# A change to a kernel

A Trainium2 kernel in raw Bass. Each change is traced through the code before it is run; then its result is given, and at the end why.

## The inputs

From the reference program:

~~~python
kernel_name = 'mk_conv_attn_hybrid_d2_conv_nchw512_r2_d289b2'
~~~

The reference program's inputs, by name, type and shape:

~~~text
x: float32 [8, 256, 32, 32]
L0_conv_norm_w: float32 [256]
L0_conv_norm_b: float32 [256]
L0_conv_qkv_w: float32 [768, 256]
L0_conv_qkv_b: float32 [768]
L0_conv_proj_w: float32 [256, 256]
L0_conv_proj_b: float32 [256]
L1_attn_W_K: float32 [256, 256]
L1_attn_b_K: float32 [256]
L1_attn_W_Q: float32 [256, 256]
L1_attn_b_Q: float32 [256]
L1_attn_W_V: float32 [256, 256]
L1_attn_b_V: float32 [256]
L1_attn_W_O: float32 [256, 256]
L1_attn_b_O: float32 [256]
L1_ffn_expert_sel: float32 [32, 256]
L1_ffn_keys: float32 [32, 256, 64]
L1_ffn_values: float32 [32, 64, 256]
~~~

## The kernel

This version passes the check below. Parts that the changes do not touch are left out, as marked.

~~~python
from contextlib import ExitStack
import numpy as np
import concourse.bass as bass
from concourse import mybir
ACT = mybir.ActivationFunctionType
ALU = mybir.AluOpType
AX_X = mybir.AxisListType.X
F32 = mybir.dt.float32
F32R = mybir.dt.float32r
BF16 = mybir.dt.bfloat16
P = 128
HALF = 512
HEADS_PER_GROUP = 4
MASKED = -1.0e30
def spread(main, side):
    out, done = [], 0
    for n, step in enumerate(main):
        out.append(step)
        upto = len(side) * (n + 1) // len(main)
        out += side[done:upto]
        done = upto
    return out
def rows_later(steps, by=2):
    out, held = [], []
    for s in steps:
        if s[0] == "row":
            held.append([s, by])
            continue
        out.append(s)
        for h in held:
            h[1] -= 1
        out += [h[0] for h in held if h[1] == 0]
        held = [h for h in held if h[1] > 0]
    return out + [h[0] for h in held]
class Steps:
    def __init__(self, tiles, halves, channel_tiles, expert_tiles):
        self.tiles, self.halves, self.groups, self.experts = tiles, halves, channel_tiles, expert_tiles
    def qk(self, st, g, halves=None):
        out = []
        for hf in range(self.halves) if halves is None else halves:
            out += [("qk", st, g, "q", hf), ("qk", st, g, "k", hf), ("stack", st, g, hf)]
        return out
    def v(self, st):
        return [("v", st, n) for n in range(self.tiles // 2)]
    def top(self, st, g, hf):
        per_half = self.tiles // self.halves
        key_halves = range(hf + 1) if st else range(self.halves)
        out = []
        for pr in range(HEADS_PER_GROUP // 2):
            for i in range(per_half * hf, per_half * (hf + 1)):
                out += [("top", st, g, pr, i, kh) for kh in key_halves]
            out += [("peak", st, g, pr, hf)] if len(key_halves) > 1 else []
            out += [("row", st, g, pr, hf)]
        return out
    def mix(self, st, g, hf, wide):
        last = self.tiles // self.halves * (hf + 1) if st else self.tiles
        return [("mix", st, g, hf, k, wide) for k in range(last)]
    def out(self, st, hf):
        return [("out", st, hf, ct) for ct in range(self.groups)]
    def first(self):
        return [("stats",), ("gn",), ("split", 0), ("split", 1)] + self.qk(0, 0) + self.v(0)[:2]
    def experts_of(self, tops):
        ups = [("up", hf, j) for hf in range(self.halves) for j in range(self.experts)]
        steps = spread(ups, tops) if tops else ups
        at = steps.index(("up", 0, self.experts - 1)) + 1
        behind = at + 2 if tops else at
        return steps[:at] + [("lower", 0)] + steps[at:behind] + [("down", 0)] + steps[behind:] + [("lower", 1)]
    def batch(self, experts):
        tops = rows_later(self.top(0, 0, 0) + self.top(0, 0, 1) + self.top(0, 1, 0) + self.top(0, 1, 1))
        if experts:
            steps = self.qk(0, 1, [0]) + [("logits",)] + self.v(0)[2:] + self.qk(0, 1, [1]) + [("inputs",)]
            steps += tops[:3] + [("turn",)] + tops[3:10] + self.experts_of(tops[10:])
        else:
            steps = self.v(0)[2:] + self.qk(0, 1) + tops
        a, b, c, d = (self.mix(0, g, hf, True) for hf in (0, 1) for g in (0, 1))
        steps += ([("down", 1)] if experts else []) + a + b[:1] + [("norm", 0, 0, 0), b[1], ("div", 0, 0, 0), b[2], ("fin", 0, 0, 0)] + b[3:]
        steps += c[:1] + [("norm", 0, 1, 0), c[1], ("div", 0, 1, 0), c[2], ("fin", 0, 1, 0), c[3]] + self.out(0, 0)
        steps += [c[4], ("lna", 0, 0), c[5], ("lnb", 0, 0), c[6], c[7], ("parts", 0)]
        steps += d[:1] + [("norm", 0, 0, 1), d[1]] + self.qk(1, 0, [0]) + [("div", 0, 0, 1), d[2], ("fin", 0, 0, 1)]
        t = rows_later(self.top(1, 0, 0))
        steps += d[3:5] + spread(d[5:8] + self.v(1)[:2], t)
        e, f, g, h = (self.mix(1, g, hf, hf == g) for hf in (0, 1) for g in (0, 1))
        t = rows_later(self.top(1, 1, 0))
        steps += e[:1] + [("norm", 0, 1, 1)] + self.qk(1, 1, [0]) + [("div", 0, 1, 1), e[1], e[2], ("fin", 0, 1, 1)]
        steps += [e[3]] + t[:3] + self.out(0, 1) + t[3:8] + [("lna", 0, 1)] + t[8:]
        steps += f[:1] + [("norm", 1, 0, 0), ("lnb", 0, 1), f[1], f[2], ("parts", 1), ("div", 1, 0, 0)]
        steps += self.qk(1, 0, [1]) + [("fin", 1, 0, 0)] + self.v(1)[2:]
        steps += spread([f[3]] + self.qk(1, 1, [1]), rows_later(self.top(1, 0, 1)))
        m = [g[1], ("div", 1, 1, 0), g[2], ("fin", 1, 1, 0)] + g[3:]
        t = rows_later(self.top(1, 1, 1))
        steps += g[:1] + [("norm", 1, 1, 0)] + spread(m[:-1], t[:-1]) + [m[-1], t[-1]]
        steps += h[:1] + [("norm", 1, 0, 1), h[1], ("div", 1, 0, 1), h[2], ("fin", 1, 0, 1), ("stats",), h[3]]
        steps += self.out(1, 0) + [("gn",), h[4], ("lna", 1, 0), h[5], ("split", 0), ("lnb", 1, 0), h[6], h[7]]
        steps += [("norm", 1, 1, 1), ("div", 1, 1, 1)] + self.qk(0, 0, [0]) + [("fin", 1, 1, 1)] + self.v(0)[:2]
        steps += self.out(1, 1)
        steps += [("split", 1), ("lna", 1, 1)] + self.qk(0, 0, [1]) + [("lnb", 1, 1)]
        return steps
    def last(self):
        return [("logits",), ("inputs",), ("turn",)] + self.experts_of([]) + [("down", 1)]
LINKS = {"stats": 3, "gn": 8, "div": 2, "lna": 1, "lnb": 5, "logits": 5}
N_CONSTS = 15
def added_up(s):
    return s[1] == 0 and s[4] < 7
def events(steps):
    kinds = {}
    def add(kind, key):
        kinds.setdefault(kind, {})[key] = len(kinds.get(kind, {})) + 1
    turn = {"one": 0, "two": 0}
    def use(bank, key):
        add(f"{bank}{turn[bank] % 2}", key)
        turn[bank] += 1
    for s in steps:
        kind = s[0]
        add(kind, s)
        if kind in ("gn", "qk", "v", "out", "lna", "lnb", "logits", "turn", "up"):
            use("one", s)
        if kind == "mix":
            for n in range(2 if s[5] else HEADS_PER_GROUP):
                use("two" if s[5] else "one", s + (n,))
        if kind in ("top", "row"):
            use("two", s)
        if kind in ("norm", "down"):
            add("acc", s)
        if kind == "mix" and added_up(s):
            add("add", s)
        if kind in ("split", "parts", "inputs"):
            add("acts", s)
        if kind == "stack":
            add(f"stacks{s[2]}{s[3]}", s[:3])
        for n in range(LINKS.get(kind, 0)):
            add("link", s + (n,))
    return kinds
def kernel_body(nc: bass.Bass, x, mats, vecs, norm_wb, sel_t, experts, out, w_dram):
    B, C, T = x.shape
    E = sel_t.shape[2]
    H = experts.shape[0] * P // E
    CT = C // P
    NH = T // HALF
    TT = T // P
    PH = HALF // P
    G = HEADS_PER_GROUP
    HD = P // G
    MID = 3 * HD
    ET = E * H // P
    EPT = P // H
    RING = 4
    SCALE = float(HD) ** -0.5
    NORM_GROUP = C // 32
    STACK = 16 * 3
    assert NH == 2 and ET * NH % RING == 0 and 4 * C == T
    plan = Steps(TT, NH, CT, ET)
    SECTIONS = {"first": plan.first(), "head": plan.batch(False), "body": plan.batch(True), "last": plan.last()}
    EVENTS = {name: events(steps) for name, steps in SECTIONS.items()}
    BEFORE = {"first": [], "head": ["first"], "body": ["first", "head"], "last": ["first", "head"]}
    class Section:
        def __init__(self, name, it=None):
            self.name, self.it = name, it
            self.steps, self.no = SECTIONS[name], EVENTS[name]
        def total(self, name, kind):
            return len(EVENTS[name].get(kind, {}))
        def value(self, kind, n, each=1):
            n += sum(self.total(b, kind) for b in BEFORE[self.name])
            if self.name == "body":
                return ((self.it - 1) * self.total("body", kind) + n) * each
            if self.name == "last":
                return ((B - 1) * self.total("body", kind) + n) * each
            return n * each
        def any(self, kind, n):
            value = n + sum(self.total(b, kind) for b in BEFORE[self.name])
            return value + ((B - 1) * self.total("body", kind) if self.name == "last" else 0) > 0
        def bank(self, u):
            return next((b, self.no[b][u]) for b in ("one0", "one1", "two0", "two1") if u in self.no.get(b, {}))
    def cols(st, i, kh):
        return min(HALF, P * (i + 1) - HALF * kh) if st else HALF
    def stacked_pairs(j):
        hi_hi, hi_lo, lo_hi = slice(0, 4, 2), slice(0, 4, 3), slice(1, 3, 1)
        return (hi_lo, hi_hi, lo_hi) if j % 2 else (hi_hi, hi_lo, lo_hi)
    def first(st, hf, k):
        return max(0, P * (k - PH * hf)) if st else 0
    def last_tile(st, hf):
        return (PH * (hf + 1) if st else TT) - 1
    def last_mix(sec, s):
        _, st, g, hf = s
        return next(m for m in sec.no["mix"] if m[1:5] == (st, g, hf, last_tile(st, hf)))
    def half(hf):
        return slice(HALF * hf, HALF * hf + HALF)
    with ExitStack() as ctx:
        def sb(name, shape, dt=F32):
            return ctx.enter_context(nc.sbuf_tensor(name, shape, dt))
        def sem(name):
            return ctx.enter_context(nc.semaphore(name))
# ... lines 192 to 214 left out
        probs = sb("probs", [P, 2, G, HALF])
# ... lines 216 to 238 left out
        ps_two = ctx.enter_context(nc.psum_tensor("ps_two", [P, 2, T], F32))
        ps_one = ctx.enter_context(nc.psum_tensor("ps_one", [P, 2, HALF], F32))
        ps_acc = ctx.enter_context(nc.psum_tensor("ps_acc", [P, 2, HALF], F32))
# ... lines 242 to 268 left out
        row_ready = sem("row_ready")
        mixed = sem("mixed")
        added = sem("added")
        acc_read = sem("acc_read")
        out_read = sem("out_read")
# ... lines 274 to 289 left out
        def f(ap):
            return ap.bitcast(F32)
        def run(eng, emit):
            emit(Section("first"), None)
            emit(Section("head"), 0)
            with eng.Fori(1, B) as it:
                emit(Section("body", it), it)
            emit(Section("last"), B)
        block = ctx.enter_context(nc.Block())
        @block.sync
        def _(sp):
# ... lines 301 to 306 left out
            def emit(sec, it):
                def hold(semaphore, kind, n, each=1):
                    sp.wait_ge(semaphore, sec.value(kind, n, each))
                    sp.sem_inc(passed, 1)
                def read(u):
                    b, n = sec.bank(u)
                    hold(bank_read[b], b, n)
                for s in sec.steps:
                    if s[0] == "stack":
# ... lines 316 to 318 left out
                        if st:
                            hold(acc_read, "acc", sec.no["acc"][("norm", 0, g, NH - 1)])
                        elif g == 0 and sec.name != "first":
                            hold(acc_read, "acc", sec.no["acc"][("norm", 1, g, NH - 1)])
                        elif sec.name == "body":
                            hold(acc_read, "acc", 0)
# ... lines 325 to 334 left out
                    if s[0] == "turn":
                        read(s)
                        for i in range(TT):
                            sp.dma_start(w_dram[:, P * i:P * i + P],
                                         w_turn[E * (i % PH):E * (i % PH) + E, i // PH, :]).then_inc(gates_out, 16)
                    if s[0] == "down":
                        hf = s[1]
                        hold(acc_read, "acc", sec.no["acc"][s])
                        where = out[B - 1:B] if sec.name == "last" else out[bass.ds(it - 1, 1)]
                        sp.dma_start(where.rearrange("a (k p) t -> p (a k) t", p=P)[:, :, half(hf)],
                                     x_res[:, :, half(hf)]).then_inc(stored[hf], 16)
            run(sp, emit)
            last = Section("last")
            sp.wait_ge(gates_out, last.value("turn", 1, 16 * TT))
            for hf in range(NH):
                sp.wait_ge(stored[hf], last.value("turn", 1, 16))
        @block.gpsimd
        def _(pool):
# ... lines 353 to 376 left out
            def emit(sec, it):
                def hold(semaphore, kind, n, each=1):
                    pool.wait_ge(semaphore, sec.value(kind, n, each))
                    pool.sem_inc(passed_too, 1)
                def load_expert(m):
                    pool.dma_start(expert_sb[:, m % RING, :], experts[m % ET]).then_inc(expert_in[m % RING], 16)
                def load_gates(m):
                    hf, j = divmod(m, ET)
                    row = w_dram[EPT * j:EPT * j + EPT, half(hf)]
                    pool.dma_start(gate_bc[:, m % RING, :],
                                   bass.AP(row.tensor, row.offset, [[T, EPT], [0, H], [1, HALF]])
                                   ).then_inc(gate_in[m % RING], 16)
                def lower(m, upper_parts, parts, c, lowered):
                    pool.wait_ge(upper_parts, sec.value("up", m + 1))
                    pool.tensor_tensor(parts[:, 2 + m % 2, :], expert_sb[:, m % RING, c:c + C],
                                       f(parts[:, m % 2, :]), ALU.subtract).then_inc(lowered, 1)
                for s in sec.steps:
# ... lines 394 to 407 left out
                    if s[0] == "up":
# ... lines 409 to 412 left out
                        if m + RING < NH * ET:
                            hold(vals_down, "up", m + 1)
                            load_expert(m + RING)
                        if 1 <= m and m - 1 + RING < NH * ET:
                            b, n = sec.bank(("up",) + divmod(m - 1, ET))
                            hold(bank_read[b], b, n)
# ... lines 419 to 421 left out
        def _(pe):
            def split(acc, lhs, rhs, start, stop):
                (lh, ll), (rh, rl) = lhs, rhs
                pe.matmul(acc, lh, rh, start=start, stop=False)
                pe.matmul(acc, lh, rl, start=False, stop=False)
                return pe.matmul(acc, ll, rh, start=False, stop=stop)
            def parts(m, k, lo, hi):
                return w_hi[:, m, k, lo:hi], w_lo[:, m, k, lo:hi]
            def expert(both, m, n):
                return both[:, m % 2, P * n:P * n + P], both[:, 2 + m % 2, P * n:P * n + P]
            def acts(k, lo, hi):
                return act_hi[:, k, lo:hi], act_lo[:, k, lo:hi]
            def emit(sec, it):
                def bank(u):
                    b, n = sec.bank(u)
                    if sec.any(b, n - 1):
                        pe.wait_ge(bank_read[b], sec.value(b, n - 1))
                    return (ps_one if b[:3] == "one" else ps_two)[:, int(b[3]), :]
                def filled(mm, u):
                    mm.then_inc(bank_full[sec.bank(u)[0]], 1)
                def read(u):
                    b, n = sec.bank(u)
                    pe.wait_ge(bank_read[b], sec.value(b, n))
                def times_values(s):
                    _, st, g, hf, k, wide = s
                    a = first(st, hf, k)
                    n = 2 if wide else G
                    read(s + (n - 2,))
                    read(s + (n - 1,))
                    if k == 0:
                        if g == 0:
                            pe.wait_ge(v_ready, sec.value("v", sec.no["v"][("v", st, (last_tile(st, hf) - 1) // 2)]))
                        if sec.any("acc", sec.no["acc"][("norm", st, g, hf)] - 1):
                            pe.wait_ge(acc_read, sec.value("acc", sec.no["acc"][("norm", st, g, hf)] - 1))
                        if sec.any("norm", sec.no["norm"][("norm", st, g, hf)] - 1):
                            pe.wait_ge(out_read, sec.value("norm", sec.no["norm"][("norm", st, g, hf)] - 1))
                    for j in range(G):
                        c = P * g + HD * j
                        mm = pe.matmul(ps_acc[HD * j:HD * j + HD, 0, a:HALF], v_sb[:, k, c:c + HD],
                                       probs[:, sec.no["mix"][s] % 2, j, a:HALF],
                                       start=(k == 0), stop=(k == last_tile(st, hf)))
                    if added_up(s):
                        mm.then_inc(mixed, 1)
                def sums(s):
                    _, st, g, hf, k, wide = s
                    a = first(st, hf, k)
                    last = k == last_tile(st, hf)
                    for j in range(G):
                        mm = pe.matmul(ps_acc[HD * j:HD * j + HD, 1, a:HALF], ones32[:],
                                       probs[:, sec.no["mix"][s] % 2, j, a:HALF],
                                       start=(k == 0 or st == 0), stop=last and st == 1)
                    if st == 0:
                        pe.wait_ge(added, sec.value("add", sec.no["add"][("mix", st, g, hf, k - 1, wide)]))
                        for j in range(G):
                            mm = pe.matmul(ps_acc[HD * j:HD * j + HD, 1, :], ones32[:], psums[:, j, :],
                                           start=False, stop=True)
                    mm.then_inc(mixed, 1)
                def times_down(hf, j):
                    m = hf * ET + j
                    pe.wait_ge(gated_down, sec.value("up", m + 1))
                    pe.wait_ge(vals_down, sec.value("up", m + 1))
                    if j == 0:
                        pe.wait_ge(acc_read, sec.value("acc", sec.no["acc"][("down", hf)] - 1))
                    for ct in range(CT):
                        mm = split(ps_acc[:, ct, :], expert(vals_parts, m, ct), (gated_hi[:, m % 2, :], gated_lo[:, m % 2, :]),
                                   j == 0, j == ET - 1)
                    mm.then_inc(downed, 1)
                for s in sec.steps:
                    kind = s[0]
                    if kind == "gn":
                        pe.wait_ge(gn_stats, sec.value("gn", sec.no["gn"][s]))
                        filled(pe.matmul(bank(s)[:, 0:2 * CT], block_w[:],
                                         small[:, 0, :, :].rearrange("p k s -> p (k s)"),
                                         start=True, stop=True), s)
                    elif kind == "qk":
                        _, st, g, w, hf = s
                        key = ("parts", hf) if st else ("split", hf)
                        if g == 0:
                            pe.wait_ge(acts_lo, sec.value("acts", sec.no["acts"][key]))
                        acc = bank(s)
                        m = 4 * st + "qk".index(w)
                        for k in range(CT):
                            mm = split(acc, parts(m, k, P * g, P * g + P),
                                       acts(k, HALF * hf, HALF * hf + HALF), k == 0, k == CT - 1)
                        filled(mm, s)
                    elif kind == "v":
# ... lines 508 to 515 left out
                    elif kind == "top":
                        _, st, g, pr, i, kh = s
                        heads = (2 * pr, 2 * pr + 1)
                        if i % PH == 0 and kh == 0:
                            for hf in [i // PH] if st else range(NH) if i == 0 else []:
                                n = sec.no[f"stacks{g}{hf}"][("stack", st, g)] if st or g else 0
                                for j in heads:
                                    pe.wait_ge(stacked[g][hf][j], sec.value(f"stacks{g}{hf}", n, STACK))
                        acc = bank(s)
                        n_keys = cols(st, i, kh)
                        diag = st == 1 and i // PH == kh
                        for e, j in enumerate(heads):
                            rows = slice(HD * e, HD * e + HD)
# ... lines 529 to 534 left out
                    elif kind == "row":
# ... lines 536 to 547 left out
                        filled(mm, s)
                    elif kind == "mix":
                        _, st, g, hf, k, wide = s
                        if k == 0:
                            pe.wait_ge(row_ready, sec.value("row", sec.no["row"][("row", st, g, G // 2 - 1, hf)]))
                        a = first(st, hf, k)
                        diag = st == 1 and k >= PH * hf
                        per = 2 if wide else 1
                        for n in range(G // per):
                            if n == 2 and k > 0:
                                times_values(("mix", st, g, hf, k - 1, wide))
                            u = s + (n,)
                            acc = bank(u)
# ... lines 561 to 568 left out
                        if k > 0:
                            if wide:
                                times_values(("mix", st, g, hf, k - 1, wide))
                            if not added_up(("mix", st, g, hf, k - 1, wide)):
                                sums(("mix", st, g, hf, k - 1, wide))
                    elif kind == "norm":
                        _, st, g, hf = s
                        times_values(last_mix(sec, s))
                        sums(last_mix(sec, s))
                    elif kind == "out":
                        _, st, hf, ct = s
                        pe.wait_ge(att_lo, sec.value("fin", sec.no["fin"][("fin", st, CT - 1, hf)]))
                        acc = bank(s)
                        for k in range(CT):
# ... lines 583 to 615 left out
                    elif kind == "up":
# ... lines 617 to 625 left out
                        if j > 1:
                            times_down(hf, j - 2)
                    elif kind == "down":
                        times_down(s[1], ET - 2)
                        times_down(s[1], ET - 1)
            pe.wait_ge(consts, N_CONSTS)
            pe.wait_ge(fills, 2)
            pe.wait_ge(weights_hi, 1)
            pe.wait_ge(weights_lo, 1)
            run(pe, emit)
        @block.scalar
        def _(act):
            act.preload_act_table_set("natural_log_exp_and_others")
            staged = probs[:, :, :, :].rearrange("p a g t -> p (a g t)")
            act.wait_ge(weights_in, 64)
            act.copy(w_hi[:, :, :, :].rearrange("p m k c -> p (m k c)"), staged).then_inc(weights_hi, 1)
            act.wait_ge(weights_lo, 1)
            def emit(sec, it):
                def full(u):
                    b, n = sec.bank(u)
                    act.wait_ge(bank_full[b], sec.value(b, n))
                    return (ps_one if b[:3] == "one" else ps_two)[:, int(b[3]), :]
                def read(u):
                    b, n = sec.bank(u)
                    act.wait_ge(bank_read[b], sec.value(b, n))
                def done(ins, u):
                    ins.then_inc(bank_read[sec.bank(u)[0]], 1)
                def logarithms():
                    return sec.value("gn", gn_seen) + sec.value("lnb", lnb_seen) + sec.value("div", div_seen)
                def inverse_root(out_, var, ready):
                    act.activation(out_, var, ACT.Ln).then_inc(logged, 1)
                    act.wait_ge(logged, logarithms())
                    act.activation(out_, out_, ACT.Exp, scale=-0.5).then_inc(ready, 1)
                def upper_keys(m):
                    r = m % RING
                    act.wait_ge(expert_in[r], (sec.value("turn", 0) * (NH * ET // RING) + m // RING + 1) * 16)
                    act.copy(keys_parts[:, m % 2, :], expert_sb[:, r, 0:C]).then_inc(keys_up, 1)
                gn_seen = lnb_seen = div_seen = 0
                adds_seen = []
                for s in sec.steps:
                    kind = s[0]
                    if kind == "gn":
                        gn_seen += 1
                        act.wait_ge(gn_var, sec.value("gn", gn_seen))
                        inverse_root(small[:, 5, :, 0], small[:, 4, :, 0], gn_root)
                    elif kind == "split":
                        hf = s[1]
                        act.wait_ge(xt_ready, sec.value("split", sec.no["split"][s]))
                        if sec.name != "first":
                            read(("out", 1, hf, CT - 1))
                        act.copy(act_hi[:, :, half(hf)], xt[:, :, :]).then_inc(acts_hi, 1)
                    elif kind == "qk":
                        _, st, g, w, hf = s
                        acc = full(s)
                        if w == "q":
                            other = 1 - g
                            n = {(0, 0): 2, (0, 1): 0, (1, 0): 1, (1, 1): 1}[(st, g)] if sec.name != "first" else 0
                            for j in range(G):
                                if sec.any(f"stacks{other}{hf}", n):
                                    act.wait_ge(stacked[other][hf][j], sec.value(f"stacks{other}{hf}", n, STACK))
                        m = 4 * st + "qk".index(w)
                        act.activation(nat[:, 2 * "qk".index(w), half(hf)], acc, ACT.Identity,
                                       bias=bias[:, m, g:g + 1]).then_inc(nat_hi_ready, 1)
                    elif kind == "v":
                        _, st, n = s
                        done(act.copy(v_sb[:, 2 * n:2 * n + 2, :].rearrange("p i c -> p (i c)"), full(s)), s)
                        b, number = sec.bank(s)
                        act.wait_ge(bank_read[b], sec.value(b, number))
                        act.sem_inc(v_ready, 1)
                    elif kind == "row":
                        _, st, g, pr, hf = s
                        b, n = sec.bank(s)
                        acc = full(s).rearrange("p (e t) -> p e t", e=2)
                        done(act.copy(q_st[MID:MID + 1, g, 2 * pr:2 * pr + 2, half(hf)], acc[MID:MID + 1, :, :]), s)
                        act.wait_ge(bank_read[b], sec.value(b, n))
                        act.sem_inc(row_ready, 1)
                    elif kind == "mix":
                        _, st, g, hf, k, wide = s
                        a = first(st, hf, k)
                        n = sec.no["mix"][s]
                        if sec.any("mix", n - 2):
                            act.wait_ge(mixed, sec.value("mix", n - 2))
                        if len(adds_seen) > 1 and sec.any("add", adds_seen[-2]):
                            act.wait_ge(added, sec.value("add", adds_seen[-2]))
                        adds_seen.append(sec.no["add"].get(s, adds_seen[-1] if adds_seen else 0))
                        if n <= 2 and sec.name == "body":
                            act.wait_ge(acc_read, sec.value("acc", sec.no["acc"][("down", NH - 1)]))
                        per = 2 if wide else 1
                        for i in range(G // per):
                            acc = full(s + (i,)).rearrange("p (g t) -> p g t", g=per)
                            done(act.activation(probs[:, n % 2, per * i:per * i + per, a:HALF], acc[:, :, a:HALF],
                                                ACT.Exp, scale=SCALE), s + (i,))
                    elif kind == "norm":
                        _, st, g, hf = s
                        act.wait_ge(mixed, sec.value("mix", sec.no["mix"][last_mix(sec, s)]))
                        if sec.any("norm", sec.no["norm"][s] - 1):
                            act.wait_ge(att_ready, sec.value("div", sec.no["norm"][s] - 1))
                        act.copy(o_sb[:], ps_acc[:, 0, :]).then_inc(out_read, 1)
                    elif kind == "div":
                        _, st, g, hf = s
                        if sec.any("lnb", lnb_seen):
                            act.wait_ge(xn_ready, sec.value("lnb", lnb_seen))
                        div_seen += 1
                        act.wait_ge(acc_read, sec.value("acc", sec.no["acc"][("norm",) + s[1:]]))
                        act.activation(rstd[:], rsum[:], ACT.Ln).then_inc(logged, 1)
                        act.wait_ge(logged, logarithms())
                        act.activation(rstd[:], rstd[:], ACT.Exp, scale=-1.0).then_inc(inverse, 1)
                    elif kind == "fin":
                        _, st, g, hf = s
                        act.wait_ge(att_ready, sec.value("div", sec.no["norm"][("norm",) + s[1:]]))
                        act.activation(act_hi[:, g, half(hf)], rsum[:], ACT.Identity,
                                       bias=bias[:, 4 * st + 2, g:g + 1]).then_inc(att_hi, 1)
                    elif kind == "lna":
                        _, ln, hf = s
                        read(s)
                        n = lnb_seen
                        if sec.any("lnb", n):
                            act.wait_ge(squared_read, sec.value("lnb", n))
                        act.activation(squares[:, :, :], xn[:, :, half(hf)], ACT.Square).then_inc(squared, 1)
                    elif kind == "lnb":
                        _, ln, hf = s
                        lnb_seen += 1
                        read(s)
                        if sec.any("lnb", lnb_seen - 1):
                            act.wait_ge(xn_ready, sec.value("lnb", lnb_seen - 1))
                        act.wait_ge(att_ready, sec.value("div", div_seen))
                        inverse_root(rstd[:], var_sb[:], ln_root)
                    elif kind == "parts":
# ... lines 754 to 783 left out
        def _(dve):
# ... lines 785 to 795 left out
            def emit(sec, it):
                def full(u):
                    b, n = sec.bank(u)
                    dve.wait_ge(bank_full[b], sec.value(b, n))
                    return (ps_one if b[:3] == "one" else ps_two)[:, int(b[3]), :]
                def read(u):
                    b, n = sec.bank(u)
                    dve.wait_ge(bank_read[b], sec.value(b, n))
                def done(ins, u):
                    ins.then_inc(bank_read[sec.bank(u)[0]], 1)
                def lower(m):
                    dve.wait_ge(gated_up, sec.value("up", m + 1))
                    dve.tensor_tensor(gated_lo[:, m % 2, :], gated[:, m % RING, :], f(gated_hi[:, m % 2, :]), ALU.subtract).then_inc(gated_down, 1)
                links = [0]
                def link(ins):
                    links[0] += 1
                    ins.then_inc(linked, 1)
                    dve.wait_ge(linked, sec.value("link", links[0]))
                def refine(y, var, tmp):
                    link(dve.tensor_tensor(tmp, var, y, ALU.mult))
                    link(dve.tensor_tensor(tmp, tmp, y, ALU.mult))
                    link(dve.tensor_scalar(tmp, tmp, -0.5, 1.5, ALU.mult, ALU.add))
                    link(dve.tensor_tensor(y, y, tmp, ALU.mult))
                for s in sec.steps:
                    kind = s[0]
                    if kind == "stats":
# ... lines 822 to 832 left out
                        dve.tensor_tensor(small[:, 0, :, 1], small[:, 1, :, 0], mv[:, :, 1],
                                          ALU.add).then_inc(gn_stats, 1)
                    elif kind == "gn":
                        n = sec.no["gn"][s]
# ... lines 837 to 840 left out
                        link(dve.tensor_tensor(small[:, 3, :, 1], small[:, 2, :, 1], small[:, 3, :, 0],
                                               ALU.subtract))
                        dve.tensor_scalar(small[:, 4, :, 0], small[:, 3, :, 1], 1e-5, None,
                                          ALU.add).then_inc(gn_var, 1)
                        dve.wait_ge(gn_root, sec.value("gn", n))
                        refine(small[:, 5, :, 0], small[:, 4, :, 0], small[:, 5, :, 1])
# ... lines 847 to 854 left out
                    elif kind == "split":
                        hf = s[1]
                        n = sec.no["split"][s]
                        if sec.any("acts", sec.no["acts"][s] - 1):
                            dve.wait_ge(acts_lo, sec.value("acts", sec.no["acts"][s] - 1))
                        for k in range(CT):
                            ins = dve.tensor_scalar(xt[:, k, :], x_in[:, k, half(hf)], small[:, 6, k, 0:1],
                                                    small[:, 7, k, 0:1], ALU.mult, ALU.add)
                        ins.then_inc(xt_ready, 1)
                        dve.wait_ge(xt_ready, sec.value("split", n))
                        dve.wait_ge(acts_hi, sec.value("acts", sec.no["acts"][s]))
                        dve.tensor_tensor(act_lo[:, :, half(hf)], xt[:, :, :], f(act_hi[:, :, half(hf)]),
                                          ALU.subtract).then_inc(acts_lo, 1)
                    elif kind == "qk":
                        _, st, g, w, hf = s
                        m, n = 4 * st + "qk".index(w), 2 * "qk".index(w)
                        acc = full(s)
                        dve.wait_ge(nat_hi_ready, sec.value("qk", sec.no["qk"][s]))
                        done(dve.scalar_tensor_tensor(out=nat[:, n + 1, half(hf)], in0=acc, scalar=bias[:, m, g:g + 1],
                                                      in1=f(nat[:, n, half(hf)]), op0=ALU.add,
                                                      op1=ALU.subtract), s)
                    elif kind == "top":
                        _, st, g, pr, i, kh = s
                        acc = full(s).rearrange("p (e t) -> p e t", e=2)
                        if i % PH == 0 and kh == 0:
                            row = sec.no["row"][("row", st, g, pr, i // PH)] - G // 2
                            if sec.any("row", row):
                                dve.wait_ge(row_ready, sec.value("row", row))
                        done(dve.reduce_max(tops[:, kh, 2 * pr:2 * pr + 2, i], acc[:, :, 0:cols(st, i, kh)], AX_X), s)
                    elif kind == "peak":
                        _, st, g, pr, hf = s
                        heads, tiles = slice(2 * pr, 2 * pr + 2), slice(PH * hf, PH * hf + PH)
                        for kh in range(NH):
                            read(("top", st, g, pr, PH * hf + PH - 1, kh))
                        dve.tensor_tensor(tops[:, 0, heads, tiles], tops[:, 0, heads, tiles],
                                          tops[:, 1, heads, tiles], ALU.max).then_inc(peaked, 1)
                    elif kind == "mix" and added_up(s):
                        _, st, g, hf, k, wide = s
                        n = sec.no["add"][s]
                        for u in range(2 if wide else G):
                            read(s + (u,))
                        if k == 0:
                            if sec.any("mix", sec.no["mix"][s] - 1):
                                dve.wait_ge(mixed, sec.value("mix", sec.no["mix"][s] - 1))
                            dve.tensor_copy(psums, probs[:, sec.no["mix"][s] % 2, :, :]).then_inc(added, 1)
                        else:
                            dve.wait_ge(added, sec.value("add", n - 1))
                            dve.tensor_tensor(psums, psums, probs[:, sec.no["mix"][s] % 2, :, :], ALU.add).then_inc(added, 1)
                    elif kind == "norm":
                        _, st, g, hf = s
                        dve.wait_ge(mixed, sec.value("mix", sec.no["mix"][last_mix(sec, s)]))
                        if sec.any("fin", sec.no["norm"][s] - 1):
                            dve.wait_ge(att_lo, sec.value("fin", sec.no["norm"][s] - 1))
                        dve.tensor_copy(rsum[:], ps_acc[:, 1, :]).then_inc(acc_read, 1)
                    elif kind == "div":
                        _, st, g, hf = s
                        dve.wait_ge(inverse, sec.value("div", sec.no["div"][s]))
                        link(dve.tensor_tensor(rsum[:], rsum[:], rstd[:], ALU.mult))
                        link(dve.scalar_tensor_tensor(out=rsum[:], in0=rsum[:], scalar=-2.0, in1=rstd[:],
                                                      op0=ALU.add, op1=ALU.mult))
                        dve.wait_ge(out_read, sec.value("div", sec.no["div"][s]))
                        dve.scalar_tensor_tensor(out=rsum[:], in0=o_sb[:], scalar=-1.0, in1=rsum[:],
                                                 op0=ALU.mult, op1=ALU.mult).then_inc(att_ready, 1)
                    elif kind == "fin":
                        _, st, g, hf = s
                        n = sec.no["fin"][s]
                        dve.wait_ge(att_ready, sec.value("div", n))
                        dve.wait_ge(att_hi, sec.value("fin", n))
                        dve.scalar_tensor_tensor(out=act_lo[:, g, half(hf)], in0=rsum[:],
                                                 scalar=bias[:, 4 * st + 2, g:g + 1],
                                                 in1=f(act_hi[:, g, half(hf)]),
                                                 op0=ALU.add, op1=ALU.subtract).then_inc(att_lo, 1)
                    elif kind == "out":
                        _, st, hf, ct = s
                        acc = full(s)
                        before = x_res if st else x_in
                        if st == 0 and sec.name == "body":
                            dve.wait_ge(stored[hf], sec.value("turn", 1, 16))
                        done(dve.scalar_tensor_tensor(out=x_res[:, ct, half(hf)], in0=acc,
                                                      scalar=bias[:, 4 * st + 3, ct:ct + 1],
                                                      in1=before[:, ct, half(hf)], op0=ALU.add, op1=ALU.add), s)
                    elif kind == "lna":
                        _, ln, hf = s
# ... lines 938 to 942 left out
                    elif kind == "lnb":
                        _, ln, hf = s
                        acc = full(s)
                        done(dve.tensor_scalar(var_sb[:], acc, 1e-5, None, ALU.add), s)
                        read(s)
                        n = sec.no["lnb"][s]
# ... lines 949 to 960 left out
                    elif kind == "logits":
                        read(s)
                        link(dve.tensor_scalar(w_tok, w_tok, 1.0, None, ALU.add))
                        link(dve.reciprocal(pad_sel[:, :, 0:E], w_tok))
                        dve.sem_inc(passed, 1)
# ... lines 966 to 989 left out
                    elif kind == "lower":
                        lower((s[1] + 1) * ET - 1)
                    elif kind == "down":
                        hf = s[1]
                        dve.wait_ge(downed, sec.value("up", (hf + 1) * ET))
                        dve.tensor_tensor(x_res[:, 0, half(hf)], ps_acc[:, 0, :], x_res[:, 0, half(hf)], ALU.add)
                        dve.tensor_tensor(x_res[:, 1, half(hf)], ps_acc[:, 1, :], x_res[:, 1, half(hf)],
                                          ALU.add).then_inc(acc_read, 1)
                assert links[0] == len(sec.no.get("link", {})), (sec.name, links[0])
            run(dve, emit)
def next_batch(it, batches):
    return it + 1 if isinstance(it, int) else (it + 1) % batches
def kernel(**inputs):
# ... lines 1003 to 1006 left out
    T = Hh * Ww
    CT = C // P
# ... lines 1009 to 1017 left out
    E, _, H = keys.shape
    ET = E * H // P
    def by_partition(m):
        return np.moveaxis(m.reshape(m.shape[:-1] + (CT, P)), -1, 0)
# ... lines 1022 to 1033 left out
    args = [nc.dram_tensor(n, v.shape, mybir.dt.from_np(v.dtype), kind="ExternalInput").ap()
            for n, v in arrays.items()]
    out = nc.dram_tensor("out_dram", (B, C, T), F32, kind="ExternalOutput").ap()
    w_dram = nc.dram_tensor("gates_dram", (E, T), F32, kind="Internal").ap()
# ... lines 1038 to 1041 left out
~~~

## The check

Each version is built for the chip and then run in the instruction-level simulator with its race detector on. The run must end, and the outputs must be finite and agree with the reference within bounds. A version can fail by a data race, a semaphore race, a deadlock, NaN or inf, wrong values, a read of memory that it has not written, or a refusal by the build. The simulator fills memory that was never written with NaN and refuses most reads of bytes that still belong to an earlier tile.

## Change 1, to the kernel above

~~~diff
--- before.py
+++ after.py
@@ -73,7 +73,7 @@
         else:
             steps = self.v(0)[2:] + self.qk(0, 1) + tops
         a, b, c, d = (self.mix(0, g, hf, True) for hf in (0, 1) for g in (0, 1))
-        steps += ([("down", 1)] if experts else []) + a + b[:1] + [("norm", 0, 0, 0), b[1], ("div", 0, 0, 0), b[2], ("fin", 0, 0, 0)] + b[3:]
+        steps += a[:1] + ([("down", 1)] if experts else []) + a[1:] + b[:1] + [("norm", 0, 0, 0), b[1], ("div", 0, 0, 0), b[2], ("fin", 0, 0, 0)] + b[3:]
         steps += c[:1] + [("norm", 0, 1, 0), c[1], ("div", 0, 1, 0), c[2], ("fin", 0, 1, 0), c[3]] + self.out(0, 0)
         steps += [c[4], ("lna", 0, 0), c[5], ("lnb", 0, 0), c[6], c[7], ("parts", 0)]
         steps += d[:1] + [("norm", 0, 0, 1), d[1]] + self.qk(1, 0, [0]) + [("div", 0, 0, 1), d[2], ("fin", 0, 0, 1)]
@@ -97,10 +97,10 @@
         return steps
     def last(self):
         return [("logits",), ("inputs",), ("turn",)] + self.experts_of([]) + [("down", 1)]
+def added_up(s):
+    return s[1] == 0 and s[4] in (1, 2, 4, 6)
 LINKS = {"stats": 3, "gn": 8, "div": 2, "lna": 1, "lnb": 5, "logits": 5}
 N_CONSTS = 15
-def added_up(s):
-    return s[1] == 0 and s[4] < 7
 def events(steps):
     kinds = {}
     def add(kind, key):
@@ -114,6 +114,8 @@
         add(kind, s)
         if kind in ("gn", "qk", "v", "out", "lna", "lnb", "logits", "turn", "up"):
             use("one", s)
+        if kind == "mix" and added_up(s):
+            add("add", s)
         if kind == "mix":
             for n in range(2 if s[5] else HEADS_PER_GROUP):
                 use("two" if s[5] else "one", s + (n,))
@@ -121,8 +123,6 @@
             use("two", s)
         if kind in ("norm", "down"):
             add("acc", s)
-        if kind == "mix" and added_up(s):
-            add("add", s)
         if kind in ("split", "parts", "inputs"):
             add("acts", s)
         if kind == "stack":
@@ -469,8 +469,8 @@
                     for j in range(G):
                         mm = pe.matmul(ps_acc[HD * j:HD * j + HD, 1, a:HALF], ones32[:],
                                        probs[:, sec.no["mix"][s] % 2, j, a:HALF],
-                                       start=(k == 0 or st == 0), stop=last and st == 1)
-                    if st == 0:
+                                       start=(k == 0), stop=last and st == 1)
+                    if last and st == 0:
                         pe.wait_ge(added, sec.value("add", sec.no["add"][("mix", st, g, hf, k - 1, wide)]))
                         for j in range(G):
                             mm = pe.matmul(ps_acc[HD * j:HD * j + HD, 1, :], ones32[:], psums[:, j, :],
@@ -661,7 +661,6 @@
                     act.wait_ge(expert_in[r], (sec.value("turn", 0) * (NH * ET // RING) + m // RING + 1) * 16)
                     act.copy(keys_parts[:, m % 2, :], expert_sb[:, r, 0:C]).then_inc(keys_up, 1)
                 gn_seen = lnb_seen = div_seen = 0
-                adds_seen = []
                 for s in sec.steps:
                     kind = s[0]
                     if kind == "gn":
@@ -705,9 +704,9 @@
                         n = sec.no["mix"][s]
                         if sec.any("mix", n - 2):
                             act.wait_ge(mixed, sec.value("mix", n - 2))
-                        if len(adds_seen) > 1 and sec.any("add", adds_seen[-2]):
-                            act.wait_ge(added, sec.value("add", adds_seen[-2]))
-                        adds_seen.append(sec.no["add"].get(s, adds_seen[-1] if adds_seen else 0))
+                        older = next((m for m in sec.no["mix"] if sec.no["mix"][m] == n - 2), None)
+                        if older in sec.no["add"]:
+                            act.wait_ge(added, sec.value("add", sec.no["add"][older]))
                         if n <= 2 and sec.name == "body":
                             act.wait_ge(acc_read, sec.value("acc", sec.no["acc"][("down", NH - 1)]))
                         per = 2 if wide else 1
@@ -889,13 +888,12 @@
                         dve.tensor_tensor(tops[:, 0, heads, tiles], tops[:, 0, heads, tiles],
                                           tops[:, 1, heads, tiles], ALU.max).then_inc(peaked, 1)
                     elif kind == "mix" and added_up(s):
-                        _, st, g, hf, k, wide = s
                         n = sec.no["add"][s]
-                        for u in range(2 if wide else G):
+                        for u in range(2 if s[5] else G):
                             read(s + (u,))
-                        if k == 0:
-                            if sec.any("mix", sec.no["mix"][s] - 1):
-                                dve.wait_ge(mixed, sec.value("mix", sec.no["mix"][s] - 1))
+                        if s[4] == 1:
+                            if sec.any("mix", sec.no["mix"][s] - 2):
+                                dve.wait_ge(mixed, sec.value("mix", sec.no["mix"][s] - 2))
                             dve.tensor_copy(psums, probs[:, sec.no["mix"][s] % 2, :, :]).then_inc(added, 1)
                         else:
                             dve.wait_ge(added, sec.value("add", n - 1))
~~~

### Trace

1. The hunks in diff order.
 - `batch`: in the body, `("down", 1)` moves behind `a[0]`. Touches `ps_two`, `ps_acc` and `acc_read`.
 - `added_up`: for st 0 it becomes k in (1, 2, 4, 6) instead of k < 7. It moves above `LINKS`.
 - `events`: the "add" numbering moves before the bank uses.
 - PE `sums`: start only at k == 0, and the psums matmuls only at the last k of st 0. Touches `ps_acc` bank 1, `added`, `mixed`.
 - ACT: `adds_seen` is removed, and the `added` wait now goes to mix n-2. Touches the `probs` slots.
 - DVE: the copy into `psums` happens at k = 1 and waits for mixed at number - 2.

2. Do the names and counts hold? `added_up` is only used by `events` and by the engine bodies, all later than its definition. The "add" kind has its own dictionary, so moving it inside the loop changes no number. Mix groups a, b, c, d are st 0 with k 0..7, which makes 4 adds each: a has 1..4, b 5..8, c 9..12, d 13..16. `down` takes no bank of "one" or "two", so the bank numbering is unchanged as well. In the acc numbering, down 1 still precedes norm(0,0,0).

3. Is the softmax sum complete? For st 0, `if not added_up(...)` calls `sums` for k = 0, 3, 5, and the norm step calls it for 7. DVE gathers 1, 2, 4, 6. Together that is each k once. At k = 7, `last and st == 0` looks up the add of k - 1 = 6, which exists. No other st 0 call looks it up, so no KeyError arises at k = 3 or 5.

4. Are the accumulation flags right? Group a, bank 1 of `ps_acc`: k = 0 has start for each j, with outputs on partitions 32j..32j+31, one quadrant each. By the Trainium skill's page on PSUM, a first matmul clears the bits of the bank on the quadrants it writes, so the four j do not disturb each other. Then k = 3, 5, 7 and the psums matmuls run with start false and add. `a` is 0 for st 0, so all 512 columns are set at k = 0. `times_values` uses bank 0, a different zero region. For st 1, start is `k == 0` as before and a(0) is 0.

5. Bank 1 is now written at k = 0 instead of at k = 7. Can that land on a sum still being read? PE issues `times_values(k=0)` before `sums(k=0)`, and it waits `acc_read` at the acc number of this norm minus 1. For b, that is norm(0,0,0), whose increment sits on `dve.tensor_copy(rsum[:], ps_acc[:, 1, :])`. For a in the body it is down 1, whose increment sits on the later DVE add, reading bank 1. Is the earlier DVE read of bank 0 covered? The increment is on the second instruction of a strict FIFO queue, so the bank 0 read is done too. `out_read` covers ACT's read of bank 0. In the head no earlier acc exists. All ordered.

6. `mixed` increments: an added k increments in `times_values`, any other in `sums`. Sequence for a: k=0 by sums in step a[1], k=1 by times_values in a[2], k=2 in a[3], k=3 by sums in a[4], up to k=7 in norm. One each, all by PE in program order. Good for counts.

7. `probs` slots. ACT at mix n writes slot n % 2 and must outlast PE's and DVE's reads of n - 2. n = 3 (a[2]): mixed >= 1 comes after values and sums of a[0]; a[0] is not added, so no DVE reader. n = 4 (a[3]): older is a[1], ACT waits added >= 1 and mixed >= 2. n = 5: older a[2], added 2. n = 6: older a[3], sums included in mixed. n = 9 (b[0]): older a[6], added 4. n = 33 (e[0]): older d[6], added 16; n = 34: older d[7], mixed only. At n = 1, 2 `older` is None, and the preceding section ended with h, st 1, which DVE never reads. Covered throughout.

8. `psums`. Its first write in b is at b[1], number 10, waiting mixed 8, which is a[7]. That increment follows PE's psums matmuls. For c[1] the number is 18, waiting 16, and likewise for d. For a[1] in the body it is number 2, waiting mixed of everything earlier. DVE reads `probs` only after `read(s + (u,))` on ACT's increments. The adds at k = 2, 4, 6 wait added n - 1, closing the same-engine read-after-write. PE's matmul at k = 7 waits added for k = 6. The live range shrinks to k 1..7, inside the former one, so whatever bytes `psums` may alias (declaration left out) see no longer occupancy.

9. Does the moved down 1 deadlock? At a[0], n = 1 in the body, ACT waits `acc_read` for down 1. The step order is lower 1, a[0], down 1, a[1].
 - PE at a[0] needs `row_ready` and the two "two" banks read; their readers belong to earlier steps. It fills them and goes on to `times_down` without needing ACT's exp.
 - DVE at a[0] has no work, since k = 0 is no longer added. Had it been, `read` would have waited for ACT, which waits for DVE's down. The new set excludes it.
 - DVE then does down 1 after `downed`, and ACT is released.
 - PE at a[1] needs the banks read by ACT's a[0], which by then can proceed.
 - `times_down` waits `gated_down` and `vals_down`. The printed DVE `lower` for the last m lies before a[0]. Part of ACT's branches, where the value parts are made, is left out; the printed lines show no ACT work tied to down.
 So no cycle shows.

10. Memory during the move: a[0] on PE writes only `ps_two`, while down 1 accumulates in `ps_acc`. ACT still writes `probs` only after down 1, for a[0] and for a[1]. SP's hold on down 1 keeps its place relative to its other steps, since SP has no printed mix work.

11. Other waits at group borders: PE at norm(0,0,0) waits added 4; DVE reaches a[6] before its norm step. ACT at b[0] waits added 4 and mixed 7; PE gives mixed 7 in step a[7]. DVE at b[1] waits mixed 8, from PE's norm step, whose waits on ACT's a[7] are already met. In d, DVE's tops between d[5] and d[7] depend only on earlier steps. No engine waits for a later step.

12. Operands: direct sums on `probs` use the form that k = 7 already issued, with the same `ones32`, and no new shape or dtype appears. Rounding changes only in the summation order.

13. Weighing. No fault follows from the printed lines. The riskiest new access is the early write of `ps_acc` bank 1 at k = 0, closed by `pe.wait_ge(acc_read, ...)` in `times_values`. The second is ACT's a[0] wait ahead of down 1, harmless because DVE skips k = 0. The remaining doubt is the hidden ACT branch for the experts. The forecast is a pass.

Verdict before the run: it passes the check (chance of passing: 90 in 100).

### Result

The version passed the check. It also gave the right result on a Trainium2 chip.

## Why change 1 passed

A near version failed with a data race:

~~~text
RaceCondition: Single-core race (core 0)
WRITE(probs) without proper synchronization with prior op READ(probs) which is DVE instruction #113, but this WRITE is only synchronized with DVE instructions through #112.
Prior Instruction I-9539 : DVE TensorTensor wait:S[added]>=3 out=[dt.float32@expert_sb_set:[[2048, 128], [1, 2048]]] in=[dt.float32@expert_sb_set:[[2048, 128], [1, 2048]], dt.float32@probs_set+2048:[[4096, 128], [1, 2048]]] op=AluOpType.add  update:S[added]++1
[cut]
~~~

From that version to this one:

~~~diff
--- before.py
+++ after.py
@@ -705,5 +705,5 @@
                         if sec.any("mix", n - 2):
                             act.wait_ge(mixed, sec.value("mix", n - 2))
-                        older = ("mix", st, g, hf, k - 2, wide)
+                        older = next((m for m in sec.no["mix"] if sec.no["mix"][m] == n - 2), None)
                         if older in sec.no["add"]:
                             act.wait_ge(added, sec.value("add", sec.no["add"][older]))
~~~

The easiest place to break is ACT's reuse of a `probs` slot at a group border. `b[0]` is mix 9 and writes slot 1, which held mix 7, `a[6]`. DVE's fourth add reads that slot. ACT's `mixed` wait asks for 7, and `added_up` makes k = 6 increment `mixed` in `times_values`, which does not wait for DVE. PE waits for add 4 only in `sums` at k = 7, before `mixed` 8. What keeps it right is looking up `older` by number: `sec.no["mix"][m] == n - 2` finds `a[6]`, and ACT waits `added` >= 4.

The near version used `("mix", st, g, hf, k - 2, wide)`. At k = 0 that key has k = -2, is not in `sec.no["add"]`, and no wait is issued. Its message fits: the unordered reader waits `S[added]>=3`, so it is add 4, and reads `probs_set+2048`, which is slot 1 (G x HALF = 2048 elements). The writer is not named; it is likely `b[0]` in the head. The slot rule comes from the code, the race from the message.

The moved `("down", 1)` is safe because `added_up` excludes k = 0, so DVE reaches down 1 without needing ACT's `a[0]`.

The trace in hindsight. Step 7 decided it: it took n = 9, found `a[6]` and add 4, exactly the wait the near version lacked.

Step 11 is false in "No engine waits for a later step": in the body ACT at `a[0]` (n = 1) waits `acc_read` for down 1, which now follows `a[0]`. Step 9 had it right.

Step 7's "the preceding section ended with h" is false for the head: `first` precedes it and holds no mix.

Steps 8 and 9 partly rested on left-out lines, the `psums` declaration and ACT's expert branches. The message places the `psums` operand in `expert_sb_set`. The pass settles both doubts for the simulator; the correct chip run shows that run completed with right values.

To carry over. When only some iterations have a second reader of a two-slot buffer, find the slot's previous user by its running number and check the first two iterations after each group border, where a key built from k - 2 names nothing.
